# A change to a kernel

A Trainium2 kernel in raw Bass. Each change is traced through the code before it is run; then its result is given, and at the end why.

## The inputs

The reference program's inputs, by name, type and shape:

~~~text
x: float32 [4096, 128]
adj: float32 [4096, 4096]
L0_gnn_h0: float32 [4096, 128]
L0_gnn_a: float32 [256, 1]
L0_gnn_temp: float32 [5]
L0_ffn_gamma: float32 [128]
L0_ffn_beta: float32 [128]
L0_ffn_Wr: float32 [128, 8]
L0_ffn_br: float32 [8]
L0_ffn_W1: float32 [8, 128, 256]
L0_ffn_b1: float32 [8, 256]
L0_ffn_W2: float32 [8, 256, 128]
L0_ffn_b2: float32 [8, 128]
~~~

## The kernel

This version passes the check below. Parts that the changes do not touch are left out, as marked.

~~~python
from contextlib import ExitStack
import concourse.bass as bass
from concourse import mybir
P = 128
N = 4096
F = 128
T = N // P
SB = 4
W = SB * P
S = T // SB
CH = 4
JB = 2 * CH
B = T // JB
E = 8
H = 256
HH = H // P
EPS = 1e-5
THRESH = 1e-6
HEADROOM = 60.0
VS = 512.0
QS = 2.0 ** -60
F32 = mybir.dt.float32
BF16 = mybir.dt.bfloat16
F16 = mybir.dt.float16
U8 = mybir.dt.uint8
U32 = mybir.dt.uint32
ALU = mybir.AluOpType
ACT = mybir.ActivationFunctionType
X = mybir.AxisListType.X
def program(nc, x, adj, h0, a, temp, gamma, beta, Wr, br, W1, b1, W2, b2, out):
    with ExitStack() as ctx:
        def sb(name, shape, dt=F32):
            return ctx.enter_context(nc.sbuf_tensor(name, shape, dt))
        def sem(name):
            return ctx.enter_context(nc.semaphore(name))
        ds = bass.ds
        XG = 4
        NG = T // SB
        feat_dram = nc.dram_tensor("feat_dram", (N, F), F32, kind="Internal").ap()
        thr_dram = nc.dram_tensor("thr_dram", (T, P), F32, kind="Internal").ap()
        edges = sb("edges", [P, T * N], U8)
        stage = sb("stage", [P, 4096])
        nat = sb("nat", [P, 2048])
        thr = sb("thr", [P, 2, W])
        v = sb("v", [P, 2, T, 2 * F], F16)
        sq = sb("sq", [P, T, 2, 6], BF16)
        ring = sb("ring", [P, 2, 4, W], BF16)
        t1 = sb("t1", [P, SB, 2 * F])
        xs = sb("xs", [P, SB, F])
        colmean = sb("colmean", [P, F])
        identb = sb("identb", [P, P], BF16)
        ident = sb("ident", [P, P])
        mean = sb("mean", [P, T])
# ... lines 54 to 62 left out
        loc = sb("loc", [P, 16, SB])
        small = sb("small", [P, 6, 8])
        acol = sb("acol", [P, 2])
        xn = edges[:, 28 * N:32 * N].bitcast(F32).rearrange("p (t d) -> p t d", d=F)
        xnt = edges[:, 24 * N:28 * N].bitcast(F32)
        pro = edges[:, 20 * N:24 * N].bitcast(F32)
        pf = pro[:, 0:1024].rearrange("p (k t) -> p k t", t=T)
        gmax = pro[:, 1024:1026]
        nbias = pro[:, 1056:1088]
        thrT = pro[0:T, 1152:1280]
        stats = pro[:, 1280:1472].rearrange("p (t c) -> p t c", c=6)
        meanvar = pro[:, 1536:1600].rearrange("p (t c) -> p t c", c=2)
        adjc = stage[:].rearrange("p (c t w) -> p c t w", c=2, t=SB)
        natb = nat[:].bitcast(BF16).rearrange("p (c t w) -> p c t w", c=2, t=SB)
        feats = stage[:].rearrange("p (t d) -> p t d", d=F)
        w1s = stage[:, 0:2048].rearrange("p (e h) -> p e h", e=E)
        w2s = stage[:, 2048:4096].rearrange("p (e k d) -> p e k d", e=E, k=HH)
        hT = [nat[:, 0:1024].rearrange("p (k w) -> p k w", k=HH),
              sb("hT1", [P, HH, W])]
        x2 = sb("x2", [P, SB, F])
        ft = nat[:, 1024:1536].rearrange("p (t d) -> p t d", d=F)
        h0s = nat[:, 1536:2048].rearrange("p (t d) -> p t d", d=F)
        xnT = thr[:, 0, :]
        prod = thr[:, 1, :]
        wrs = sb("wrs", [P, E])
        b2s = sb("b2s", [E, F])
        bcol = sb("bcol", [P, E, HH])
        gb = sb("gb", [P, 2])
        brb = sb("brb", [P, E])
        iota = sb("iota", [P, E])
        lg = sb("lg", [P, SB, E])
        top = sb("top", [P, SB, 8])
        tix = sb("tix", [P, SB, 8], U32)
        wf = sb("wf", [P, 2, SB, E])
        wT = thr[0:E, 1, :]
        bank = [ctx.enter_context(nc.psum_tensor(f"bank{i}", [P, 512], F32)) for i in range(8)]
        acc, sqb = bank[0:4], bank[4]
        tp = [bank[5], bank[6]]
        hb = [bank[5], bank[6]]
        yb = [bank[4], bank[7]]
        x_in = [sem(f"x_in{g}") for g in range(XG)]
        a_in, w_in = sem("a_in"), sem("w_in")
        const_done = sem("const_done")
        adj_in = [sem("adj_in0"), sem("adj_in1")]
        ln_done, sq_done = sem("ln_done"), sem("sq_done")
        norm_done = [sem("norm_dve"), sem("norm_act")]
        turned, copied = sem("turned"), [sem("copied_dve"), sem("copied_act")]
        hi_done = sem("hi_done")
        pro_dve, pro_act, pro_pe = sem("pro_dve"), sem("pro_act"), sem("pro_pe")
        thr_out, thr_in, thr_free = sem("thr_out"), sem("thr_in"), sem("thr_free")
        v_done = sem("v_done")
        gt_done, gt2_done, tp_done, code_done = sem("gt_done"), sem("gt2_done"), sem("tp_done"), sem("code_done")
        pos_ready, neg_ready, ring_free = sem("pos_ready"), sem("neg_ready"), sem("ring_free")
        scale_ready, evac_done, acc_free = sem("scale_ready"), sem("evac_done"), sem("acc_free")
        xs_in, feat_ready, feat_out = sem("xs_in"), sem("feat_ready"), sem("feat_out")
        sums_ready, inverse_ready = sem("sums_ready"), sem("inverse_ready")
        combined, rows_done = sem("combined"), sem("rows_done")
        f_in = [sem(f"f_in{k}") for k in range(3)]
        v2_done, weights_in = sem("v2_done"), sem("weights_in")
        mean_done = sem("mean_done")
        x2_in, ln2_var, ln2_sqrt, xn2_ready = sem("x2_in"), sem("ln2_var"), sem("ln2_sqrt"), sem("xn2_ready")
        xT_done, xT_ready, lg_done, gap_ready, gap_exp = (
            sem("xT_done"), sem("xT_ready"), sem("lg_done"), sem("gap_ready"), sem("gap_exp"))
        wf_ready, wT_done, wT_ready, b2_done, b2_added = (
            sem("wf_ready"), sem("wT_done"), sem("wT_ready"), sem("b2_done"), sem("b2_added"))
        h_done, h_ready, y_done, y_added = sem("h_done"), sem("h_ready"), sem("y_done"), sem("y_added")
        out_ready, out_done, x_used, x2_free = sem("out_ready"), sem("out_done"), sem("x_used"), sem("x2_free")
        adj_v = adj.rearrange("(t p) (k w) -> p t k w", p=P, w=CH * P)
        x_v = x.rearrange("(t p) d -> p t d", p=P)
        h0_v = h0.rearrange("(t p) d -> p t d", p=P)
        out_v = out.rearrange("(t p) d -> p t d", p=P)
        feat_v = feat_dram.rearrange("(t p) d -> p t d", p=P)
        RING = 4
        PAIRS = T // 2
        BP = JB // 2
        FG = (0, JB, T - SB, T)
        FE = 4
        def row(ap, n):
            return ap.rearrange("(o n) -> o n", o=1).to_broadcast([P, n])
        block = ctx.enter_context(nc.Block())
        @block.sync
        def _(sp):
# ... lines 145 to 151 left out
            def chunk(s, b, c):
                sp.dma_start(adjc[:, c], adj_v[:, ds(s * SB, SB), b * 2 + c, :]).then_inc(adj_in[c], 16)
            def next_chunks(s, b):
                for c in range(2):
                    sp.wait_ge(gt_done, s * (2 * B) + (2 * b + c - 1))
                    sp.wait_ge(gt2_done, s * (2 * B) + (2 * b + c - 1))
                    chunk(s, b, c)
            def thresholds(s):
                sp.dma_start(thr[:, 0, :].rearrange("p (t d) -> p t d", d=P),
                             thr_dram[ds(s * SB, SB), :].unsqueeze(0).to_broadcast([P, SB, P])
                             ).then_inc(thr_in, 16)
            def rows(s):
                sp.wait_ge(feat_out, s * 16 + 16)
                sp.dma_start(xs[:], x_v[:, ds(s * SB, SB), :]).then_inc(xs_in, 16)
            def store_features(s):
                sp.wait_ge(feat_ready, s + 1)
                sp.dma_start(feat_v[:, ds(s * SB, SB), :], xs[:]).then_inc(feat_out, 16)
            def superblock(s, first=False, last=False):
                if not first:
                    next_chunks(s, 0)
                    rows(s - 1)
                next_chunks(s, 1)
                if not last:
                    sp.wait_ge(thr_free, s + 1)
                    thresholds(s + 1)
                next_chunks(s, 2)
                next_chunks(s, 3)
                if not first:
                    store_features(s - 1)
            chunk(0, 0, 0)
            chunk(0, 0, 1)
            sp.wait_ge(pro_act, 1)
            sp.dma_start(thr_dram, thrT).then_inc(thr_out, 16)
            sp.wait_ge(thr_out, 16)
            thresholds(0)
            sp.sem_inc(feat_out, 16)
            superblock(0, first=True)
            with sp.Fori(1, S - 1, 1) as s:
                superblock(s)
            superblock(S - 1, last=True)
            rows(S - 1)
            sp.wait_ge(gt_done, 2 * B * S)
            sp.wait_ge(gt2_done, 2 * B * S)
            for k in range(2):
                sp.dma_start(feats[:, FG[k]:FG[k + 1]], feat_v[:, FG[k]:FG[k + 1]]).then_inc(f_in[k], 16)
            store_features(S - 1)
            sp.wait_ge(feat_out, 16 * S + 16)
            sp.dma_start(feats[:, FG[2]:T], feat_v[:, FG[2]:T]).then_inc(f_in[2], 16)
            sp.wait_ge(v2_done, PAIRS)
            sp.wait_ge(mean_done, 1)
            sp.dma_start(w1s, W1.rearrange("e d h -> d e h")).then_inc(weights_in, 16)
            sp.dma_start(w2s, W2.rearrange("e (k h) d -> h e k d", h=P)).then_inc(weights_in, 16)
            sp.sem_inc(x2_free, 1)
            with sp.Fori(0, S, 1) as s:
                sp.wait_ge(out_ready, s + 1)
                sp.dma_start(out_v[:, ds(s * SB, SB), :], x2[:]).then_inc(out_done, 16)
                sp.wait_ge(out_done, s * 16 + 16)
                sp.sem_inc(x2_free, 1)
            sp.wait_ge(out_done, 16 * S)
        raw = loc[:, 2:6].rearrange("p k t -> p (k t)")
        factors = raw.rearrange("p (t g) -> p t g", g=4)
        @block.gpsimd
        def _(pool):
            nc.gpsimd.memset(identb[:], 0.0)
            nc.gpsimd.memset(ident[:], 0.0)
            nc.gpsimd.memset(meancol[:], 1.0 / N)
            nc.gpsimd.iota(iota[:], [[1, E]], base=0, channel_multiplier=0,
                           allow_small_or_imprecise_dtypes=True)
            pool.drain()
            nc.gpsimd.affine_select(out=identb[:], in_=identb[:], compare_op=ALU.not_equal, fill=1.0,
                                    base=0, pattern=[[-1, P]], channel_multiplier=1)
            nc.gpsimd.affine_select(out=ident[:], in_=ident[:], compare_op=ALU.not_equal, fill=1.0,
                                    base=0, pattern=[[-1, P]], channel_multiplier=1)
            pool.drain().then_inc(const_done, 1)
            pool.dma_start(wrs[:], Wr).then_inc(w_in, 16)
            pool.dma_start(b2s[:], b2).then_inc(w_in, 16)
            pool.dma_start(gb[:, 0:1], gamma.rearrange("(d o) -> d o", o=1)).then_inc(w_in, 16)
            pool.dma_start(gb[:, 1:2], beta.rearrange("(d o) -> d o", o=1)).then_inc(w_in, 16)
            pool.dma_start(brb[:], row(br, E)).then_inc(w_in, 16)
            with nc.allow_non_contiguous_dma(reason="8 KiB of biases, once"):
                pool.dma_start(bcol[:], b1.rearrange("e (k h) -> h e k", h=P)).then_inc(w_in, 16)
            pool.wait_ge(pro_dve, 1)
            nc.gpsimd.partition_all_reduce(gmax[:, 1:2], gmax[:, 0:1], P,
                                           bass.bass_isa.ReduceOp.max).then_inc(pro_dve, 1)
            def softmax_sums(s):
                sl = ds(s * SB, SB)
# ... lines 238 to 274 left out
            def features(s):
# ... lines 276 to 283 left out
                pool.drain()
                nc.gpsimd.tensor_tensor(xs[:], xs[:], mu, ALU.add)
                pool.drain()
                nc.gpsimd.tensor_scalar(t1[:, :, 0:F], xs[:], -THRESH, THRESH, ALU.max, ALU.min)
                pool.drain()
                nc.gpsimd.tensor_tensor(xs[:], xs[:], t1[:, :, 0:F], ALU.subtract).then_inc(feat_ready, 1)
                pool.drain().then_inc(rows_done, 1)
            def finish_rows(s):
                pool.wait_ge(combined, s + 1)
                softmax_sums(s)
                row_scales(s)
                features(s)
            pool.wait_ge(pro_dve, 4)
            with pool.Fori(0, S, 1) as s:
                finish_rows(s)
            def rows2(s):
                pool.dma_start(xs[:], x_v[:, ds(s * SB, SB), :]).then_inc(x2_in, 16)
                pool.dma_start(h0s, h0_v[:, ds(s * SB, SB), :]).then_inc(x2_in, 16)
                pool.dma_start(ft, feat_v[:, ds(s * SB, SB), :]).then_inc(x2_in, 16)
            pool.wait_ge(v2_done, PAIRS)
            rows2(0)
            with pool.Fori(1, S, 1) as s:
                pool.wait_ge(v2_done, PAIRS)
                pool.wait_ge(x_used, s)
                rows2(s)
        @block.scalar
        def _(act):
            act.wait_ge(ln_done, 1)
            nc.scalar.activation(rstd[:], meanvar[:, :, 1], ACT.Sqrt).then_inc(sq_done, 1)
            act.wait_ge(ln_done, 2)
            for g in range(1, NG, 2):
                for t in range(g * SB, (g + 1) * SB):
                    ins = nc.scalar.activation(xn[:, t], xn[:, t], ACT.Identity, scale=rstd[:, t:t + 1],
                                               bias=nbias[:, t:t + 1])
                ins.then_inc(norm_done[1], 1)
            for g in range(1, NG, 2):
                act.wait_ge(turned, g + 1)
                nc.scalar.activation(xnt[:, g * W:(g + 1) * W], bank[g % 7][:], ACT.Copy).then_inc(copied[1], 1)
            def edge_signs(c, landed):
                act.wait_ge(adj_in[c], landed)
                nc.scalar.activation(natb[:, c, 0:SB - 1], adjc[:, c, 0:SB - 1], ACT.Sign).then_inc(gt_done, 1)
            def positive_masks(s, jt, pair, p, coded=False):
                for q in range(2):
                    if not coded:
                        act.wait_ge(code_done, pair * 2 + (q + 1))
                    act.wait_ge(ring_free, pair * 2 + (q + 1))
                    nc.scalar.activation(ring[:, 0, (2 * p + q) % 4, :],
                                               edges[:, ds((jt + q) * N + s * W, W)], ACT.Relu,
                                               bias=kpow[:, 1, ds(jt + q, 1)], scale=kpow[:, 0, ds(jt + q, 1)]
                                         ).then_inc(pos_ready, 1)
            def evacuate(s, pairs, weights):
                if weights is row_weight:
                    act.wait_ge(rows_done, s + 1)
                act.wait_ge(ring_free, pairs * 2 + RING)
                for t in range(SB):
                    nc.scalar.activation(t1[:, t, :], acc[t][:, 0:2 * F], ACT.Copy,
                                         scale=weights(s, t)).then_inc(evac_done, 1)
            def row_weight(s, t):
                return wts[:, ds(s * SB + t, 1), 0]
            def row_scale(s, t):
                return cc[:, ds(s * SB + t, 1), 0]
            def high_parts(src, jt):
                for t, g in ((jt, 0), (jt, 1), (jt + 1, 0)):
                    ins = nc.scalar.activation(v[:, g, t, 0:F], src[:, t], ACT.Copy, scale=mant[:, g, t:t + 1])
                ins.then_inc(hi_done, 1)
            def step(s, b, prev=None, first=False, last=False):
                n = s * B + b
                edge_signs(1, n * 16 + 16)
                for p in range(BP):
                    if p == BP // 2 and not last:
                        edge_signs(0, n * 16 + 32)
                    if first:
                        high_parts(xn, b * JB + 2 * p)
                    positive_masks(s, b * JB + 2 * p, n * BP + p, p)
                    if prev is not None and p == 1:
                        evacuate(prev, s * PAIRS, row_weight)
            def superblock(s, first=False, last=False):
                step(s, 0, None if first else s - 1, first=first)
                for b in range(1, B):
                    step(s, b, first=first, last=last and b == B - 1)
            edge_signs(0, 16)
            act.wait_ge(pro_pe, 2)
            nc.scalar.activation(thrT, bank[3][0:T, 0:P], ACT.Copy).then_inc(pro_act, 1)
            act.wait_ge(a_in, 32)
            nc.scalar.activation(coe[:, 5:10], coe[:, 0:5], ACT.Exp, scale=-1.0).then_inc(pro_act, 1)
            act.wait_ge(pro_dve, 3)
            nc.scalar.activation(pf[:, 8:12], pf[:, 4:8], ACT.Exp).then_inc(pro_act, 1)
            act.wait_ge(pro_dve, 4)
            superblock(0, first=True)
            with act.Fori(1, S - 1, 1) as s:
                superblock(s)
            superblock(S - 1, last=True)
            evacuate(S - 1, S * PAIRS, row_weight)
            def gelu(s, e):
                for k in range(HH):
                    act.wait_ge(h_done, s * (E * HH) + (e * HH + k + 1))
                    if k == 0:
                        act.wait_ge(y_done, s * E + (e + 1))
                    nc.scalar.activation(hT[e % 2][:, k, :], hb[k][:], ACT.Gelu,
                                         bias=bcol[:, e, k:k + 1]).then_inc(h_ready, 1)
            def propagate(s, front, tail):
                for p in range(PAIRS):
                    if tail is not None and p < E - (FE - 1):
                        gelu(tail, FE - 1 + p)
                    if front is not None and p > PAIRS - FE:
                        gelu(front, p - (PAIRS - FE) - 1)
                    if front is None and tail is None:
                        if 2 * p in FG:
                            act.wait_ge(f_in[FG.index(2 * p)], 16)
                        high_parts(feats, 2 * p)
                    if s is not None:
                        positive_masks(s, 2 * p, (s + S) * PAIRS + p, p, coded=True)
                    if front is None:
                        continue
                    if p == 1:
                        evacuate(front, front * PAIRS + (S + 1) * PAIRS, row_scale)
                    if p == 5:
                        act.wait_ge(ln2_var, front + 1)
                        nc.scalar.activation(loc[:, 8, :], loc[:, 7, :], ACT.Sqrt).then_inc(ln2_sqrt, 1)
                    if p == 10:
                        act.wait_ge(gap_ready, front + 1)
                        nc.scalar.activation(small[:, 1, 0:SB], small[:, 0, 0:SB], ACT.Exp).then_inc(gap_exp, 1)
# ... lines 406 to 412 left out
        def _(dve):
            def bc(ap, n=T):
                return ap.unsqueeze(2).to_broadcast([P, n, F])
# ... lines 416 to 438 left out
            def edge_signs(c, landed):
                dve.wait_ge(adj_in[c], landed)
                nc.vector.tensor_scalar(natb[:, c, SB - 1], adjc[:, c, SB - 1], 0.0, None,
                                        ALU.is_gt).then_inc(gt2_done, 1)
# ... lines 443 to 447 left out
            nc.vector.tensor_scalar(pf[:, 3], pf[:, 1], -1.0, None, ALU.mult).then_inc(ln_done, 1)
            nc.vector.tensor_reduce(gmax[:, 0:1], pf[:, 2], X, ALU.max).then_inc(pro_dve, 1)
            nc.vector.tensor_copy(f2[:], pf[:, 2])
            dve.wait_ge(pro_act, 2)
# ... lines 452 to 502 left out
            dve.drain().then_inc(pro_dve, 1)
            def split(src, g, t0, n, scratch):
                nc.vector.tensor_tensor(scratch, src, bc(mant[:, g, t0:t0 + n], n), ALU.mult)
                dve.drain()
                nc.vector.tensor_copy(v[:, g, t0:t0 + n, 0:F], scratch)
                dve.drain()
                return nc.vector.tensor_tensor(v[:, g, t0:t0 + n, F:2 * F], scratch,
                                               v[:, g, t0:t0 + n, 0:F], ALU.subtract)
            def low_parts(src, jt, made):
                hi, lo = v[:, :, :, 0:F], v[:, :, :, F:2 * F]
                nc.vector.tensor_scalar(hi[:, 1, jt + 1], src[:, jt + 1], mant[:, 1, jt + 1:jt + 2], None, ALU.mult)
                dve.wait_ge(hi_done, made)
                for t, g in ((jt, 0), (jt, 1), (jt + 1, 0), (jt + 1, 1)):
                    if (t, g) == (jt + 1, 1):
                        dve.drain()
                    ins = nc.vector.scalar_tensor_tensor(lo[:, g, t], src[:, t], mant[:, g, t:t + 1],
                                                         hi[:, g, t], ALU.mult, ALU.subtract)
                return ins
            def codes(s, b, n, p):
                dve.wait_ge(tp_done, n * BP + (p + 1))
                for q in (2 * p, 2 * p + 1):
                    jt = b * JB + q
                    nc.vector.scalar_tensor_tensor(
                        edges[:, ds(jt * N + s * W, W)], thr[:, 1, :], f2[:, ds(jt, 1)],
                        tp[p % 2][:].bitcast(F16)[:, (q % 2) * W:(q % 2 + 1) * W], ALU.is_lt, ALU.add
                    ).then_inc(code_done, 1)
            def negative_masks(s, jt, pair, p, coded=False):
                for q in range(2):
                    dve.wait_ge(ring_free, pair * 2 + (q + 1))
                    if not coded:
                        dve.wait_ge(code_done, pair * 2 + (q + 1))
                    nc.vector.tensor_scalar(ring[:, 1, (2 * p + q) % 4, :],
                                                  edges[:, ds((jt + q) * N + s * W, W)], 2.0,
                                                  kpow[:, 2, ds(jt + q, 1)], ALU.is_equal, ALU.mult
                                            ).then_inc(neg_ready, 1)
            def combine(s, evacuated, weights):
                for t in range(SB):
                    dve.wait_ge(evac_done, evacuated + (t + 1))
                    nc.vector.scalar_tensor_tensor(t1[:, t, :], acc[t][:, 2 * F:4 * F], weights(s, t),
                                                   t1[:, t, :], ALU.mult, ALU.add).then_inc(acc_free, 1)
                return dve.drain()
            def read_squares(s):
                dve.wait_ge(rows_done, s)
                dve.wait_ge(ring_free, s * (2 * PAIRS) + RING)
                nc.vector.tensor_reduce(raw, sqb[:, 0:SB * 12].rearrange("p (g c) -> p g c", c=3), X, ALU.add)
                dve.drain()
            def invert_sums(s):
                dve.wait_ge(sums_ready, s + 1)
                nc.vector.reciprocal(loc[:, 8], loc[:, 7]).then_inc(inverse_ready, 1)
            def row_weight(s, t):
                return wts[:, ds(s * SB + t, 1), 2]
            def row_scale(s, t):
                return cc[:, ds(s * SB + t, 1), 1]
            def step(s, b, prev=None, first=False, last=False):
                n = s * B + b
                for p in range(BP):
                    if p == 0:
                        edge_signs(1, n * 16 + 16)
                    if p == BP // 2 and not last:
                        edge_signs(0, n * 16 + 32)
                    codes(s, b, n, p)
                    if first:
                        low_parts(xn, b * JB + 2 * p, b * BP + p + 1).then_inc(v_done, 1)
                    if p:
                        negative_masks(s, b * JB + 2 * (p - 1), n * BP + (p - 1), p - 1)
                    if prev is not None and p == 1:
                        read_squares(s)
                        combine(prev, prev * SB, row_weight).then_inc(combined, 1)
                    if prev is not None and p == 2:
                        invert_sums(prev)
                negative_masks(s, b * JB + 2 * (BP - 1), n * BP + (BP - 1), BP - 1)
            def superblock(s, first=False, last=False):
# ... lines 575 to 578 left out
                if first:
                    for b in range(1, B):
                        step(s, b, first=True)
                    return
                with dve.Fori(1, B - 1 if last else B, 1) as b:
                    step(s, b)
                if last:
                    step(s, B - 1, last=True)
            superblock(0, first=True)
            with dve.Fori(1, S - 1, 1) as s:
                superblock(s)
            superblock(S - 1, last=True)
            read_squares(S)
            combine(S - 1, (S - 1) * SB, row_weight).then_inc(combined, 1)
            dve.wait_ge(w_in, 96)
            def attended(s):
                sl = ds(s * SB, SB)
                nc.vector.tensor_copy(loc[:, 6], cc[:, sl, 2])
                nc.vector.tensor_scalar(loc[:, 2], rs[:, sl], coe[:, 1:2], coe[:, 10:11], ALU.mult, ALU.add)
                nc.vector.tensor_tensor(t1[:, :, 0:F], t1[:, :, 0:F], t1[:, :, F:2 * F], ALU.add)
                dve.drain()
                for t in range(SB):
                    nc.vector.scalar_tensor_tensor(t1[:, t, 0:F], colmean[:], loc[:, 6, t:t + 1],
                                                   t1[:, t, 0:F], ALU.mult, ALU.add)
                dve.drain()
                dve.wait_ge(x2_in, s * 48 + 48)
            def layer_rows(s):
                pu = t1[:, :, 0:F]
                nc.vector.scalar_tensor_tensor(ft, pu, coe[:, 8:9], ft, ALU.mult, ALU.add)
                nc.vector.scalar_tensor_tensor(xs[:], pu, coe[:, 1:2], xs[:], ALU.mult, ALU.add)
                dve.drain()
                nc.vector.scalar_tensor_tensor(xs[:], h0s, coe[:, 11:12], xs[:], ALU.mult, ALU.add)
                dve.drain()
                for t in range(SB):
                    nc.vector.scalar_tensor_tensor(xs[:, t, :], ft[:, t, :], loc[:, 2, t:t + 1], xs[:, t, :],
                                                   ALU.mult, ALU.add)
                dve.drain()
            def norm_stats():
                for t in range(SB):
                    nc.vector.bn_stats(small[:, 2 + t, 0:6], xs[:, t, :])
                dve.drain()
                for t in range(SB):
                    nc.vector.bn_aggr(loc[:, 9:11, t], small[:, 2 + t, 0:6])
                dve.drain()
                nc.vector.tensor_scalar(loc[:, 11], loc[:, 10], EPS, EPS, ALU.add, ALU.mult)
                dve.drain()
                nc.vector.tensor_tensor(loc[:, 7], loc[:, 11], loc[:, 10], ALU.add).then_inc(ln2_var, 1)
            def norm_rows(s):
                dve.wait_ge(ln2_sqrt, s + 1)
                nc.vector.reciprocal(loc[:, 12], loc[:, 8])
                dve.drain()
                for t in range(SB):
                    ins = nc.vector.tensor_scalar(t1[:, t, 0:F], xs[:, t, :], loc[:, 9, t:t + 1],
                                                  loc[:, 12, t:t + 1], ALU.subtract, ALU.mult)
                ins.then_inc(xn2_ready, 1)
            def norm_columns(s):
                dve.wait_ge(xT_done, s + 1)
                nc.vector.tensor_scalar(xnT, hb[0][:], gb[:, 0:1], gb[:, 1:2], ALU.mult, ALU.add).then_inc(xT_ready, 1)
            def two_largest(s):
                dve.wait_ge(lg_done, s + 1)
                nc.vector.tensor_tensor(lg[:], hb[1][:, 0:SB * E].rearrange("p (t e) -> p t e", e=E),
                                        brb[:].unsqueeze(1).to_broadcast([P, SB, E]), ALU.add)
                dve.drain()
                for t in range(SB):
                    nc.vector.max(top[:, t, :], lg[:, t, :])
                dve.drain()
                for t in range(SB):
                    nc.vector.max_index(tix[:, t, :], top[:, t, :], lg[:, t, :])
                nc.vector.tensor_tensor(small[:, 0, 0:SB], top[:, :, 1], top[:, :, 0], ALU.subtract).then_inc(gap_ready, 1)
                dve.drain()
                nc.vector.tensor_copy(top[:, :, 2:4], tix[:, :, 0:2])
            def expert_weights(s):
# ... lines 651 to 657 left out
                for t in range(SB):
                    for k in range(2):
                        nc.vector.tensor_scalar(wf[:, k, t, :], iota[:], top[:, t, 2 + k:3 + k],
                                                loc[:, 14 + k, t:t + 1], ALU.is_equal, ALU.mult)
                dve.drain()
                nc.vector.tensor_tensor(wf[:, 0], wf[:, 0], wf[:, 1], ALU.add).then_inc(wf_ready, 1)
            def expert_biases(s):
                dve.wait_ge(wT_done, s + 1)
                nc.vector.tensor_copy(wT, yb[1][0:E, :]).then_inc(wT_ready, 1)
                dve.wait_ge(b2_done, s + 1)
                dve.wait_ge(x2_free, s + 1)
                nc.vector.tensor_tensor(x2[:], xs[:], yb[0][:].rearrange("p (t d) -> p t d", d=F), ALU.add).then_inc(b2_added, 1)
                dve.drain().then_inc(x_used, 1)
            def add_expert(s, e):
                dve.wait_ge(y_done, s * E + (e + 3))
                if e == 0:
                    dve.wait_ge(b2_added, s + 1)
                else:
                    dve.wait_ge(y_added, s * E + (e + 1))
                for t in range(SB):
                    ins = nc.vector.scalar_tensor_tensor(
                        x2[:, t, :], yb[(e + 1) % 2][:, t * F:(t + 1) * F], wf[:, 0, t, e:e + 1],
                        x2[:, t, :], ALU.mult, ALU.add)
                ins.then_inc(y_added, 1)
            def propagate(s, front, tail):
                for p in range(PAIRS):
                    if front is None and tail is None:
                        if 2 * p in FG:
                            dve.wait_ge(f_in[FG.index(2 * p)], 16)
                        low_parts(feats, 2 * p, PAIRS + p + 1).then_inc(v2_done, 1)
                        if p == 2:
                            invert_sums(S - 1)
                    if s is not None:
                        negative_masks(s, 2 * p, (s + S) * PAIRS + p, p, coded=True)
                    if tail is not None and p < E - (FE - 2):
                        add_expert(tail, FE - 2 + p)
                        if FE - 2 + p == E - 1:
                            dve.drain().then_inc(out_ready, 1)
                    if front is None:
                        continue
                    if p == 1:
                        combine(front, (front + S) * SB, row_scale)
                    if p == 2:
                        attended(front)
                    if p == 3:
                        layer_rows(front)
                    if p == 4:
                        norm_stats()
                    if p == 5:
                        norm_rows(front)
                    if p == 7:
                        norm_columns(front)
                    if p == 9:
                        two_largest(front)
                    if p == 10:
                        expert_weights(front)
                    if p == 12:
                        expert_biases(front)
                    if p > PAIRS - FE + 1:
                        add_expert(front, p - (PAIRS - FE + 2))
            propagate(0, None, None)
            dve.wait_ge(mean_done, 1)
            nc.vector.tensor_copy(colmean[:], bank[7][:, 0:F])
            dve.drain()
            dve.wait_ge(w_in, 96)
            propagate(1, 0, None)
            with dve.Fori(2, S, 1) as s:
                propagate(s, s - 1, s - 2)
            propagate(None, S - 1, S - 2)
            propagate(None, None, S - 1)
        @block.tensor
        def _(pe):
            pe.sem_inc(ring_free, RING)
            pe.sem_inc(acc_free, SB)
            pe.sem_inc(rows_done, 1)
            pe.wait_ge(const_done, 1)
            for g in range(NG):
                pe.wait_ge(norm_done[g % 2], g // 2 + 1)
                if g >= 7:
                    pe.wait_ge(copied[(g - 7) % 2], (g - 7) // 2 + 1)
                for t in range(SB):
                    tr = nc.tensor.transpose(bank[g % 7][:, t * P:(t + 1) * P], xn[:, g * SB + t], ident[:])
                tr.then_inc(turned, 1)
            pe.wait_ge(a_in, 32)
            for t in range(T):
                g = t // SB
                if t % SB == 0:
                    pe.wait_ge(copied[g % 2], g // 2 + 1)
                mm = nc.tensor.matmul(bank[7][:, 2 * t:2 * t + 2], xnt[:, t * P:(t + 1) * P], acol[:],
                                      start=True, stop=True)
            mm.then_inc(pro_pe, 1)
            def turn(p, chunks):
                pe.wait_ge(gt_done, chunks)
                pe.wait_ge(gt2_done, chunks)
                for q in range(2):
                    for t in range(SB):
                        k = (2 * p + q) % CH
                        tr = nc.tensor.transpose(
                            tp[p % 2][:].bitcast(BF16)[:, q * W + t * P:q * W + (t + 1) * P],
                            natb[:, (p * 2) // CH % 2, t, k * P:(k + 1) * P], identb[:])
                tr.then_inc(tp_done, 1)
            def sums(s, jt, pair, p, first, squares, before=0):
                for q in range(2):
# ... lines 761 to 763 left out
                    for t in range(SB):
                        if lead:
                            pe.wait_ge(acc_free, s * SB + (before * SB + t + 1))
                        for g in range(2):
# ... lines 768 to 770 left out
                            if squares:
                                o = (t * 2 + g) * 6
                                mm = nc.tensor.matmul(sqb[:, o:o + 6], lhs, sq[:, ds(jt + q, 1), g, :],
                                                      start=lead and g == 0 and t == 0, stop=False,
                                                      skip_group_check=True)
                    mm.then_inc(ring_free, 1)
            def step(s, b, first=False, last=False):
                n = s * B + b
                for p in range(BP):
                    if p < BP - 2 or not last:
                        pe.wait_ge(code_done, (n * BP + p) * 2 + 2)
                        turn((p + 2) % BP, n * 2 + ((p + 2) // 2 + 1))
                    pe.wait_ge(v_done, b * BP + p + 1)
                    sums(s, b * JB + 2 * p, n * BP + p, p, first and p == 0, True)
            def superblock(s, last=False):
                step(s, 0, first=True)
                with pe.Fori(1, B - 1 if last else B, 1) as b:
                    step(s, b)
                if last:
                    step(s, B - 1, last=True)
            turn(0, 1)
            turn(1, 1)
            pe.wait_ge(ln_done, 3)
            nc.tensor.transpose(bank[3][0:T, 0:P], pf[:, 3], ident[:]).then_inc(pro_pe, 1)
            for t in range(T):
                mm = nc.tensor.matmul(bank[4][:, 0:F], meancol[:].to_broadcast([P, P]), xn[:, t], start=(t == 0), stop=(t == T - 1))
            mm.then_inc(pro_pe, 1)
            with pe.Fori(0, S - 1, 1) as s:
                superblock(s)
            superblock(S - 1, last=True)
            pe.sem_inc(y_done, 2)
            pe.sem_inc(y_added, 1)
            def rows_to_columns(s):
                pe.wait_ge(xn2_ready, s + 1)
                for t in range(SB):
                    tr = nc.tensor.transpose(hb[0][:, t * P:(t + 1) * P], t1[:, t, 0:F], ident[:])
                tr.then_inc(xT_done, 1)
            def logits(s):
                pe.wait_ge(xT_ready, s + 1)
                for t in range(SB):
                    mm = nc.tensor.matmul(hb[1][:, t * E:(t + 1) * E], xnT[:, t * P:(t + 1) * P], wrs[:],
                                          start=True, stop=True)
                mm.then_inc(lg_done, 1)
            def weights_to_columns(s):
                pe.wait_ge(wf_ready, s + 1)
                pe.wait_ge(y_added, s * E + 1)
                for t in range(SB):
                    tr = nc.tensor.transpose(yb[1][0:E, t * P:(t + 1) * P], wf[:, 0, t, :], ident[:])
                tr.then_inc(wT_done, 1)
            def expert_biases(s):
                pe.wait_ge(wT_ready, s + 1)
                for t in range(SB):
                    mm = nc.tensor.matmul(yb[0][:, t * F:(t + 1) * F], wT[:, t * P:(t + 1) * P], b2s[:],
                                          start=True, stop=True)
                mm.then_inc(b2_done, 1)
            def hidden(s, e):
                for k in range(HH):
                    if e == 0 and k:
                        pe.wait_ge(gap_ready, s + 1)
                    if e:
                        pe.wait_ge(h_ready, s * (E * HH) + (e * HH + k - 1))
                    nc.tensor.matmul(hb[k][:], w1s[:, e, k * P:(k + 1) * P], xnT,
                                     start=True, stop=True).then_inc(h_done, 1)
            def expert_rows(s, e):
                pe.wait_ge(h_ready, s * (E * HH) + (e * HH + 2))
                pe.wait_ge(y_added, s * E + max(e, 1))
                if e == 1:
                    pe.wait_ge(b2_added, s + 1)
                for t in range(SB):
                    for k in range(HH):
                        mm = nc.tensor.matmul(yb[(e + 1) % 2][:, t * F:(t + 1) * F],
                                              hT[e % 2][:, k, t * P:(t + 1) * P], w2s[:, e, k, :],
                                              start=(k == 0), stop=(k == HH - 1))
                mm.then_inc(y_done, 1)
            def propagate(s, front, tail):
                for p in range(PAIRS):
                    if s is not None:
                        if front is None:
                            pe.wait_ge(v2_done, p + 1)
                        sums(s, 2 * p, (s + S) * PAIRS + p, p, p == 0, False, S)
                        if front is None:
                            for t in (2 * p, 2 * p + 1):
                                mm = nc.tensor.matmul(bank[7][:, 0:F], meancol[:].to_broadcast([P, P]), feats[:, t],
                                                      start=(t == 0), stop=(t == T - 1))
                            if p == PAIRS - 1:
                                mm.then_inc(mean_done, 1)
                    if tail is not None and p < E - FE:
                        if FE + p + 1 < E:
                            hidden(tail, FE + p + 1)
                        expert_rows(tail, FE + p)
                    if front is None:
                        continue
                    if p == 5:
                        rows_to_columns(front)
                    if p == 7:
                        logits(front)
                    if p == 9:
                        hidden(front, 0)
                    if p == 10:
                        weights_to_columns(front)
                    if p == 11:
                        expert_biases(front)
                    if p >= PAIRS - FE:
                        hidden(front, p - (PAIRS - FE) + 1)
                        expert_rows(front, p - (PAIRS - FE))
            pe.wait_ge(w_in, 96)
            propagate(0, None, None)
            pe.wait_ge(weights_in, 32)
            propagate(1, 0, None)
            with pe.Fori(2, S, 1) as s:
                propagate(s, s - 1, s - 2)
            propagate(None, S - 1, S - 2)
            propagate(None, None, S - 1)
_INS = ["x", "adj", "L0_gnn_h0", "L0_gnn_a", "L0_gnn_temp", "L0_ffn_gamma", "L0_ffn_beta", "L0_ffn_Wr",
        "L0_ffn_br", "L0_ffn_W1", "L0_ffn_b1", "L0_ffn_W2", "L0_ffn_b2"]
def kernel(**inputs):
    import numpy as _np
    import concourse.bacc as _bacc
    from concourse import mybir as _mybir
    from concourse.bass_utils import run_bass_kernel_spmd as _run
    nc = _bacc.Bacc("TRN2", target_bir_lowering=False, num_devices=1, dynamic_dma_scratch_size=8192)
    arrays, args = {}, []
    for name in _INS:
        arr = _np.ascontiguousarray(inputs[name])
        arrays[f"in_{name}"] = arr
        args.append(nc.dram_tensor(f"in_{name}", arr.shape, _mybir.dt.from_np(arr.dtype), kind="ExternalInput").ap())
    args.append(nc.dram_tensor("out_x", (N, F), F32, kind="ExternalOutput").ap())
# ... lines 898 to 901 left out
~~~

## The check

Each version is built for the chip and then run in the instruction-level simulator with its race detector on. The run must end, and the outputs must be finite and agree with the reference within bounds. A version can fail by a data race, a semaphore race, a deadlock, NaN or inf, wrong values, a read of memory that it has not written, or a refusal by the build. The simulator fills memory that was never written with NaN and refuses most reads of bytes that still belong to an earlier tile.

## Change 1, to the kernel above

~~~diff
--- before.py
+++ after.py
@@ -75,10 +75,13 @@
         adjc = stage[:].rearrange("p (c t w) -> p c t w", c=2, t=SB)
         natb = nat[:].bitcast(BF16).rearrange("p (c t w) -> p c t w", c=2, t=SB)
         feats = stage[:].rearrange("p (t d) -> p t d", d=F)
-        w1s = stage[:, 0:2048].rearrange("p (e h) -> p e h", e=E)
+        w1 = stage[:, 0:2048].bitcast(F16).rearrange("p (k e h) -> p k e h", k=2, e=E)
         w2s = stage[:, 2048:4096].rearrange("p (e k d) -> p e k d", e=E, k=HH)
         hT = [nat[:, 0:1024].rearrange("p (k w) -> p k w", k=HH),
               sb("hT1", [P, HH, W])]
+        w1s = [part.rearrange("p k (e h) -> p (k e) h", h=H) for part in hT]
+        z = sb("z", [P, 2, W], F16)
+        bound = sb("bound", [P, 8])
         x2 = sb("x2", [P, SB, F])
         ft = nat[:, 1024:1536].rearrange("p (t d) -> p t d", d=F)
         h0s = nat[:, 1536:2048].rearrange("p (t d) -> p t d", d=F)
@@ -93,7 +96,7 @@
         lg = sb("lg", [P, SB, E])
         top = sb("top", [P, SB, 8])
         tix = sb("tix", [P, SB, 8], U32)
-        wf = sb("wf", [P, 2, SB, E])
+        wf = identb[:].bitcast(F32).rearrange("p (k t e) -> p k t e", k=2, t=SB)
         wT = thr[0:E, 1, :]
         bank = [ctx.enter_context(nc.psum_tensor(f"bank{i}", [P, 512], F32)) for i in range(8)]
         acc, sqb = bank[0:4], bank[4]
@@ -119,6 +122,7 @@
         combined, rows_done = sem("combined"), sem("rows_done")
         f_in = [sem(f"f_in{k}") for k in range(3)]
         v2_done, weights_in = sem("v2_done"), sem("weights_in")
+        w1_in, bounds_done, w1_split, z_ready = sem("w1_in"), sem("bounds_done"), sem("w1_split"), sem("z_ready")
         mean_done = sem("mean_done")
         x2_in, ln2_var, ln2_sqrt, xn2_ready = sem("x2_in"), sem("ln2_var"), sem("ln2_sqrt"), sem("xn2_ready")
         xT_done, xT_ready, lg_done, gap_ready, gap_exp = (
@@ -192,6 +196,9 @@
             rows(S - 1)
             sp.wait_ge(gt_done, 2 * B * S)
             sp.wait_ge(gt2_done, 2 * B * S)
+            sp.wait_ge(code_done, 2 * S * PAIRS)
+            for k in range(2):
+                sp.dma_start(w1s[k], W1[k * (E // 2):(k + 1) * (E // 2)].rearrange("e d h -> d e h")).then_inc(w1_in, 16)
             for k in range(2):
                 sp.dma_start(feats[:, FG[k]:FG[k + 1]], feat_v[:, FG[k]:FG[k + 1]]).then_inc(f_in[k], 16)
             store_features(S - 1)
@@ -199,7 +206,6 @@
             sp.dma_start(feats[:, FG[2]:T], feat_v[:, FG[2]:T]).then_inc(f_in[2], 16)
             sp.wait_ge(v2_done, PAIRS)
             sp.wait_ge(mean_done, 1)
-            sp.dma_start(w1s, W1.rearrange("e d h -> d e h")).then_inc(weights_in, 16)
             sp.dma_start(w2s, W2.rearrange("e (k h) d -> h e k d", h=P)).then_inc(weights_in, 16)
             sp.sem_inc(x2_free, 1)
             with sp.Fori(0, S, 1) as s:
@@ -296,6 +302,9 @@
             pool.wait_ge(pro_dve, 4)
             with pool.Fori(0, S, 1) as s:
                 finish_rows(s)
+            pool.wait_ge(bounds_done, 1)
+            nc.gpsimd.partition_all_reduce(bound[:, 2:4], bound[:, 0:2], P,
+                                           bass.bass_isa.ReduceOp.max).then_inc(bounds_done, 1)
             def rows2(s):
                 pool.dma_start(xs[:], x_v[:, ds(s * SB, SB), :]).then_inc(x2_in, 16)
                 pool.dma_start(h0s, h0_v[:, ds(s * SB, SB), :]).then_inc(x2_in, 16)
@@ -380,7 +389,8 @@
                     if k == 0:
                         act.wait_ge(y_done, s * E + (e + 1))
                     nc.scalar.activation(hT[e % 2][:, k, :], hb[k][:], ACT.Gelu,
-                                         bias=bcol[:, e, k:k + 1]).then_inc(h_ready, 1)
+                                         bias=bcol[:, e, k:k + 1],
+                                         scale=bound[:, 6:7]).then_inc(h_ready, 1)
             def propagate(s, front, tail):
                 for p in range(PAIRS):
                     if tail is not None and p < E - (FE - 1):
@@ -591,6 +601,47 @@
             read_squares(S)
             combine(S - 1, (S - 1) * SB, row_weight).then_inc(combined, 1)
             dve.wait_ge(w_in, 96)
+            def bounds():
+                dve.wait_ge(w1_in, 32)
+                dve.wait_ge(w_in, 96)
+                for k in range(2):
+                    part = w1s[k].rearrange("p e h -> p (e h)")
+                    nc.vector.tensor_reduce(loc[:, 0, k:k + 1], part, X, ALU.max)
+                    nc.vector.tensor_reduce(loc[:, 1, k:k + 1], part, X, ALU.min)
+                dve.drain()
+                nc.vector.tensor_scalar(loc[:, 1, 0:2], loc[:, 1, 0:2], -1.0, None, ALU.mult)
+                nc.vector.tensor_scalar(loc[:, 0, 2:4], gb[:], -1.0, None, ALU.mult)
+                dve.drain()
+                nc.vector.tensor_tensor(loc[:, 0, 0:2], loc[:, 0, 0:2], loc[:, 1, 0:2], ALU.max)
+                nc.vector.tensor_tensor(loc[:, 0, 2:4], loc[:, 0, 2:4], gb[:], ALU.max)
+                dve.drain()
+                nc.vector.tensor_tensor(bound[:, 0:1], loc[:, 0, 0:1], loc[:, 0, 1:2], ALU.max)
+                nc.vector.scalar_tensor_tensor(bound[:, 1:2], loc[:, 0, 2:3], 12.0, loc[:, 0, 3:4],
+                                               ALU.mult, ALU.add).then_inc(bounds_done, 1)
+            def scales():
+                dve.wait_ge(bounds_done, 2)
+                nc.vector.tensor_scalar(bound[:, 2:4], bound[:, 2:4], 1e-18, None, ALU.max)
+                dve.drain()
+                nc.vector.tensor_scalar(bound[:, 4:6].bitcast(U32), bound[:, 2:4].bitcast(U32), 0x7F800000, None,
+                                        ALU.bitwise_and)
+                dve.drain()
+                nc.vector.tensor_scalar(bound[:, 4:6], bound[:, 4:6], 2.0 ** -13, None, ALU.mult)
+                dve.drain()
+                nc.vector.reciprocal(bound[:, 2:4], bound[:, 4:6])
+                nc.vector.tensor_tensor(bound[:, 6:7], bound[:, 4:5], bound[:, 5:6], ALU.mult)
+                dve.drain()
+            def split_weights(q):
+                src = w1s[q // 2][:, q % 2 * 2:q % 2 * 2 + 2]
+                hi, lo = w1[:, 0, 2 * q:2 * q + 2], w1[:, 1, 2 * q:2 * q + 2]
+                nc.vector.tensor_scalar(hi, src, bound[:, 2:3], None, ALU.mult)
+                dve.drain()
+                nc.vector.scalar_tensor_tensor(lo, src, bound[:, 2:3], hi, ALU.mult,
+                                               ALU.subtract).then_inc(w1_split, 1)
+            def split_columns():
+                nc.vector.tensor_scalar(z[:, 0], xnT, bound[:, 3:4], None, ALU.mult)
+                dve.drain()
+                nc.vector.scalar_tensor_tensor(z[:, 1], xnT, bound[:, 3:4], z[:, 0], ALU.mult,
+                                               ALU.subtract).then_inc(z_ready, 1)
             def attended(s):
                 sl = ds(s * SB, SB)
                 nc.vector.tensor_copy(loc[:, 6], cc[:, sl, 2])
@@ -687,6 +738,8 @@
                         low_parts(feats, 2 * p, PAIRS + p + 1).then_inc(v2_done, 1)
                         if p == 2:
                             invert_sums(S - 1)
+                        if p == 8:
+                            bounds()
                     if s is not None:
                         negative_masks(s, 2 * p, (s + S) * PAIRS + p, p, coded=True)
                     if tail is not None and p < E - (FE - 2):
@@ -705,8 +758,12 @@
                         norm_stats()
                     if p == 5:
                         norm_rows(front)
+                    if tail is None and s is not None and p >= 2 and p < 6:
+                        split_weights(p - 2)
                     if p == 7:
                         norm_columns(front)
+                    if p == 8:
+                        split_columns()
                     if p == 9:
                         two_largest(front)
                     if p == 10:
@@ -718,8 +775,7 @@
             propagate(0, None, None)
             dve.wait_ge(mean_done, 1)
             nc.vector.tensor_copy(colmean[:], bank[7][:, 0:F])
-            dve.drain()
-            dve.wait_ge(w_in, 96)
+            scales()
             propagate(1, 0, None)
             with dve.Fori(2, S, 1) as s:
                 propagate(s, s - 1, s - 2)
@@ -825,12 +881,17 @@
                 mm.then_inc(b2_done, 1)
             def hidden(s, e):
                 for k in range(HH):
+                    if e == 0 and k == 0:
+                        pe.wait_ge(w1_split, 4)
+                        pe.wait_ge(z_ready, s + 1)
                     if e == 0 and k:
                         pe.wait_ge(gap_ready, s + 1)
                     if e:
                         pe.wait_ge(h_ready, s * (E * HH) + (e * HH + k - 1))
-                    nc.tensor.matmul(hb[k][:], w1s[:, e, k * P:(k + 1) * P], xnT,
-                                     start=True, stop=True).then_inc(h_done, 1)
+                    for i, j in ((0, 0), (0, 1), (1, 0)):
+                        mm = nc.tensor.matmul(hb[k][:], w1[:, i, e, k * P:(k + 1) * P], z[:, j],
+                                              start=(i + j == 0), stop=(i == 1))
+                    mm.then_inc(h_done, 1)
             def expert_rows(s, e):
                 pe.wait_ge(h_ready, s * (E * HH) + (e * HH + 2))
                 pe.wait_ge(y_added, s * E + max(e, 1))
@@ -875,7 +936,7 @@
                         expert_rows(front, p - (PAIRS - FE))
             pe.wait_ge(w_in, 96)
             propagate(0, None, None)
-            pe.wait_ge(weights_in, 32)
+            pe.wait_ge(weights_in, 16)
             propagate(1, 0, None)
             with pe.Fori(2, S, 1) as s:
                 propagate(s, s - 1, s - 2)
~~~

### Trace

1. The diff, hunk by hunk.
- Aliases: `w1` is an F16 view of `stage[:, 0:2048]`; `w1s` becomes two F32 views over `hT[0]` (`nat[:, 0:1024]`) and `hT1`; `z` and `bound` are new.
- `wf` moves onto `identb`.
- Semaphores `w1_in`, `bounds_done`, `w1_split`, `z_ready` are new.
- SP waits for `code_done`, then loads W1 in two DMAs before the feature loads; the later W1 load goes.
- Pool: one all-reduce on `bound` after its row loop.
- ACT: `gelu` gains `scale=bound[:, 6:7]`.
- DVE: `bounds`, `scales`, `split_weights`, `split_columns` and their call sites; one drain and one `w_in` wait go.
- PE: `hidden` does three F16 matmuls per `k`, with new waits; `weights_in` 32 becomes 16.

2. Shapes. `w1` has 2048 * 2 = 4096 halves = 2 * 8 * 256. Each `hT` part is [P, 2, 512], giving [P, 4, 256], and `W1[0:4]` turned to "d e h" is [128, 4, 256]. `identb` is 256 bytes = 64 F32 = 2 * 4 * 8. All agree.

3. Space in bytes per partition. edges 131072, stage 16384, nat 8192, thr 4096, v 32768, sq 768, ring 8192, t1 4096, xs 2048, colmean 512, identb 256, ident 512, mean 128, loc 256, small 192, acol 8, hT1 4096, x2 2048 make 215624. The small router tiles (wrs to tix) add 1064: 216688. With z 2048 and bound 32 the sum is 218768, against about 221,000 if the scratch is the 8192 asked for. That leaves about 2,200 for the tiles of lines 54 to 62, which are left out. The names used suggest small T-sized tiles, but the sum cannot be completed; nothing printed shows an overflow.

4. Can the W1 load overwrite `natb` while PE reads it? The last `turn` increments `tp_done`, `codes` waits for it, and `code_done` totals S*B*BP*2 = 8*4*4*2 = 256, equal to `2 * S * PAIRS`. SP waits for 256, so every transpose has finished. The two sign engines are covered by 64 on `gt_done` and `gt2_done`. The same chain orders the last read of `identb` before `wf` is written. Could SP block the codes it waits for? The last chunks and thresholds are issued earlier, so no cycle.

5. `w1` over `feats`. `split_weights` sits after `if front is None: continue` and needs `tail is None and s is not None`, so only `propagate(1, 0, None)` runs it, p = 2..5, q = 0..3, columns e = 0..7. DVE waited for `mean_done` (last PE read of `feats`) and for every `hi_done`. `w2s` uses the other half of `stage`. Closed.

6. Does `gelu` overwrite the raw W1 before it is split? `hidden(0, 0)` waits `w1_split` 4, all four parts; `h_done` precedes `gelu`. That chain also orders `bound[:, 6:7]` before ACT reads it. The counts of `w1_in` (32) and `weights_in` (16) match their DMAs.

7. `bounds_done`: DVE increments to 1, Pool waits 1 and adds one, DVE waits 2 in `scales`. Pool first finishes `finish_rows(7)`. DVE runs `bounds` at p = 8, ahead of `f_in[2]` at p = 14, so Pool's last store is not needed by it. No deadlock. The `loc` rows 0 and 1 that `bounds` writes may be used by Pool in `row_scales` or `features`; those lines are left out, so this remains open.

8. Arithmetic. The mask 0x7F800000 keeps the exponent, and 2^-13 scaling bounds the scaled values below 2^14, inside F16. A normalised row of 128 stays below 12, so `12*|gamma| + |beta|` bounds `xnT`. The hi/lo products drop only lo*lo; the start flag is on (0,0), stop on (1,0). `bound[:, 6:7]` undoes both scales. Each step in `scales` that reads an earlier result has a drain before it. The removed drain after `colmean` is replaced by those in `scales`, and `bounds` holds the `w_in` wait.

9. `z` against old readers. `hidden(tail, 7)` is PE work at p = 2; `rows_to_columns` follows on PE at p = 5 and raises `xT_done`, for which `norm_columns` waits. MATMULs complete in program order, so `z` may be rewritten at p = 8. Closed.

10. Who orders the read of `xnT` in `split_columns`? At p = 7 DVE runs `nc.vector.tensor_scalar(xnT, hb[0][:], ...).then_inc(xT_ready, 1)`. At p = 8 it runs `nc.vector.tensor_scalar(z[:, 0], xnT, bound[:, 3:4], ...)`. There is no drain in `norm_columns`, none at the head of `split_columns`, and DVE never waits for `xT_ready`.

11. Could an intervening wait imply completion? For s = 1, `negative_masks` at p = 8 waits for `ring_free` up to (s+S)*32 + 18. Four were given at the start, so this proves 14 sums of this pass, pairs 0 to 6. PE's `logits`, which waits for `xT_ready`, comes after pair 7. The wait therefore does not cover the write of `xnT`. Add_expert for the tail stops at p = 5, so its waits do not help. The loop trips s = 2..7 have the same layout.

12. In `propagate(None, 7, 6)` there are no masks at all: `norm_columns(7)` and `split_columns()` are consecutive DVE instructions, a write of `thr[:, 0, :]` and a read of the same 512 columns. The Trainium skill's VectorE page states that the pipeline flush between operations does not make a same-engine read-after-write safe, and that a tail just written reads stale without a semaphore. The kernel elsewhere obeys this: `negative_masks` waits for DVE's own `code_done`, and `add_expert` for its own `y_added`. Here the pair is unordered. The second read, for `z[:, 1]`, follows a drain and is safe.

13. Weighing. Loads, aliases, counts and scaling hold in the printed code. The space total and Pool's use of `loc` rest on left-out lines. The unordered write and read of `xnT` exist in every schedule and would be met first in `propagate(1, 0, None)`. The forecast is a data race report on `xnT`.

Verdict before the run: it fails with a data race (chance of passing: 8 in 100).

### Result

The version failed with a data race.

~~~text
RaceCondition: Single-core race (core 0)
READ(thr) without proper synchronization with prior op WRITE(thr) which is DVE instruction #1028, but this READ is only synchronized with DVE instructions through #1025.
Prior Instruction I-3299 : DVE TensorScalarPtr wait:S[xT_done]>=1 out=[dt.float32@thr_set:[[1024, 128], [1, 512]]] in=[dt.float32@bank5_set:[[512, 128], [1, 512]], dt.float32@gb_set:[[2, 128], [1, 1]], dt.float32@gb_set+1:[[2, 128], [1, 1]]] op0=AluOpType.mult reverse0=False op1=AluOpType.add reverse1=False apply_transpose=False is_tensor_scalar_addr=False is_scalar_tensor_tensor=False is_tensor_tensor_scan=False negate_second_output=False  update:S[xT_ready]++1
Current Instruction I-3304 : DVE TensorScalarPtr out=[dt.float16@z_set:[[1024, 128], [1, 512]]] in=[dt.float32@thr_set:[[1024, 128], [1, 512]], dt.float32@bound_set+3:[[8, 128], [1, 1]]] op0=AluOpType.mult reverse0=False op1=AluOpType.bypass reverse1=False apply_transpose=False is_tensor_scalar_addr=False is_scalar_tensor_tensor=False is_tensor_tensor_scan=False negate_second_output=False 
~~~

## Trying a fix

Steps 10 to 12 found this fault. The WRITE(thr), I-3299, is `norm_columns` filling `xnT`, DVE #1028; the READ, I-3304, is the first instruction of `split_columns`, writing `z[:, 0]`, synchronised only through #1025. A drain before that read supplies the missing order for every pass.

~~~diff
--- before.py
+++ after.py
@@ -639,4 +639,5 @@
                                                ALU.subtract).then_inc(w1_split, 1)
             def split_columns():
+                dve.drain()
                 nc.vector.tensor_scalar(z[:, 0], xnT, bound[:, 3:4], None, ALU.mult)
                 dve.drain()
~~~

The drain completes the write of `xnT` before either read in `split_columns`, including the pass without masks, and it changes no semaphore count or space. `split_weights` and the second read of `xnT` already have their drains. The run passed `bounds` and `scales` before stopping, which weighs against a race on `loc`. Still untested are the three-matmul products, the mask and scale values, and `wf` on `identb`; their printed orders and arithmetic hold. Chance of passing: 85 in 100.

The patched version passed the check.

The run confirms that the drain ends the race and that no second fault showed in the check; the patched version was not run on a chip. It cures the fault: the write of `xnT` is finished before either read in `split_columns`. The drain also waits for the masks issued before it, where a wait on `xT_ready` would name the one write. Nothing of the change is lost.

## Why change 1 failed

The deciding rule is that DVE program order alone does not order a write and a later read; it comes from the message and from the Trainium skill's VectorE page. Before the change the only readers of `xnT` were on PE: `logits` waits for `xT_ready`, and `hidden` follows it in PE's queue. No DVE instruction read it.

Harm on a chip is unclear (not run). That page measured stale scalars and a stale tail read at once, and says one intervening DVE operation removes the effect. Masks intervene in most passes. In `propagate(None, S - 1, S - 2)` the pair is adjacent, but the reader sweeps all 512 columns and reaches the tail late, a case that was not measured there.

The trace in hindsight. Steps 10 to 12 decided it, and their count for the masks holds. One slip: step 7 speaks of "Pool's last store", but `store_features` is issued by SP; the conclusion about deadlock is unaffected. Two doubts rested on left-out lines: the space total in step 3 and Pool's use of `loc` in step 7. The patched version keeps both and passes, which settles them for the build and the simulator's check only.

To carry over. When a change adds a reader of a buffer on the engine that writes it, check for a drain, or a wait that implies that the write has completed, before the first read. A semaphore increment on which another engine waits orders the pair only if the writing engine itself waits, before the read, for that increment or for something signalled after the other engine's wait. Waits that prove only older work do not order the pair.
